# A change to a kernel

A Trainium2 kernel in raw Bass. Each change is traced through the code before it is run; then its result is given, and at the end why.

## The inputs

From the reference program:

~~~python
kernel_name = 'mk_conv_seq_d2_conv_nchw64_dc40f8'
~~~

The reference program's inputs, by name, type and shape:

~~~text
x: float32 [4, 64, 80, 80]
L0_conv_mask: float32 [1, 1, 80, 80]
L1_conv_mask: float32 [1, 1, 80, 80]
~~~

## The kernel

This version passes the check below. Parts that the changes do not touch are left out, as marked.

~~~python
from contextlib import ExitStack
import concourse.bass as bass
from concourse import mybir
F32 = mybir.dt.float32
F16 = mybir.dt.float16
ALU = mybir.AluOpType
ACT = mybir.ActivationFunctionType
AX = mybir.AxisListType
LAYERS, IMAGES, C, SIDE = 2, 4, 64, 80
UNITS = LAYERS * IMAGES
HALF = SIDE // 2
STRIPS, TILES = 3, 14
PITCH = HALF + 2
TW = STRIPS * PITCH
FROWS = TILES + 2
FLEN = FROWS * TW + 4
WRAP = 2 * PITCH
CLEN = TILES * TW + WRAP
GLEN = TW + CLEN
CHUNKS = [(0, 4), (4, 4), (8, 3), (11, 3)]
NK = len(CHUNKS)
ZSCALE = 4096.0
BIG = 1.0e30
FREE = 2
ZFREE = 4
SFREE = 4
EXP_AND_LN = 6
def contextual_attention(nc, x, mask0, mask1, ident, valid, out):
    mid = nc.dram_tensor("mid", (IMAGES, C, SIDE, SIDE), F32, kind="Internal").ap()
    with ExitStack() as ctx:
        def sb(name, shape, dt):
            return ctx.enter_context(nc.sbuf_tensor(name, shape, dt))
        def ps(name, shape):
            return ctx.enter_context(nc.psum_tensor(name, shape, F32))
        def sem(name):
            return ctx.enter_context(nc.semaphore(name))
        G = sb("G", [TW, TILES * GLEN], F32)
        HL = sb("HL", [128, FLEN], F16)
        LH = sb("LH", [128, FLEN], F16)
        H1 = sb("H1", [128, FLEN], F16)
        HV = sb("HV", [128, FLEN], F16)
        XP = sb("XP", [128, TILES * STRIPS, 2 * PITCH], F32)
        Bh = sb("Bh", [TW, TILES * 2 * 128], F16)
        Bl = sb("Bl", [TW, TILES * 2 * 128], F16)
        SQ = sb("SQ", [128, FLEN], F32)
        RB = sb("RB", [TW, TILES * TW], F32)
        BC = sb("BC", [TW, CLEN], F32)
        SH = sb("SH", [TW, SFREE, 4 * TW], F32)
        SHJ = sb("SHJ", [TW, 4 * TW], F32)
        Z = sb("Z", [TW, FREE, 4 * TW], F32)
        Zh = sb("Zh", [TW, ZFREE, 4 * TW], F16)
        Zl = sb("Zl", [TW, ZFREE, 4 * TW], F16)
        BX = sb("BX", [128, FROWS * TW], F32)
        S = BX[0:TW, 0:FREE * 4 * TW].rearrange("p (r n) -> p r n", r=FREE)
        OSB = BX[:, FREE * 4 * TW:].rearrange("p (s w) -> p s w", w=2 * PITCH)
        idn = sb("idn", [128, 128], F32)
        ones = sb("ones", [128, 1], F32)
# ... lines 58 to 62 left out
        nsq = sb("nsq", [TW, TILES], F32)
# ... lines 64 to 68 left out
        R = sb("R", [TW, TILES], F32)
        RA = sb("RA", [TW, UNITS * TILES], F32)
# ... lines 71 to 81 left out
        psM = ps("psM", [128, FREE, 512])
        const_in = sem("const_in")
        cleared = sem("cleared")
        mask_in = sem("mask_in")
        mask_step = sem("mask_step")
        mask_cols = sem("mask_cols")
        mask_ready = sem("mask_ready")
        x_in = sem("x_in")
        h_inner = sem("h_inner")
        h_made = sem("h_made")
        l_inner = sem("l_inner")
        l_made = sem("l_made")
        f_in = sem("f_in")
        box_step = sem("box_step")
        norm_cols = sem("norm_cols")
        r_step = sem("r_step")
        root_made = sem("root_made")
        r_psum = sem("r_psum")
        r_rows = sem("r_rows")
        blk_psum = sem("blk_psum")
# ... lines 102 to 106 left out
        act_gate = sem("act_gate")
        dve_gate = sem("dve_gate")
        pe_gate = sem("pe_gate")
        sp_gate = sem("sp_gate")
        pool_gate = sem("pool_gate")
        neg_made = sem("neg_made")
        s_read = sem("s_read")
# ... lines 114 to 127 left out
        z_used = sem("z_used")
        o_read = sem("o_read")
        stored = sem("stored")
        NB = NK * TILES
        GROUPS = 4
        PAIRS = TILES // 2
        CLEARED = 10
        BOX_STEPS = 5
        R_STEPS = 7
        LSE_STEPS = 6
        def cols(k, wrap=True):
            s0, n = CHUNKS[k]
            return (s0 + 1) * TW, n * TW + (WRAP if wrap and k == NK - 1 else 0)
        def out_parts(k):
            s0, n = CHUNKS[k]
            for j in range(STRIPS):
                q = [TILES * j + s for s in range(s0, s0 + n + (k == NK - 1)) if s > 0 or j == 0]
                for a in range(2):
                    rows = [r for r in q if 1 - a <= r <= HALF - a]
                    if rows:
                        yield a, j, rows[0] - TILES * j - s0, len(rows), rows[0] - 1 + a
        def pair_of(k, i):
            return (i + PAIRS - 2) % PAIRS if k == NK - 1 else i
        def block_groups(i):
            return [g for g in (2 * i, 2 * i + 1) if g < PAIRS]
        N_OUT = [len(list(out_parts(k))) for k in range(NK)]
        N_X = 6
        N_F = 6
        block = ctx.enter_context(nc.Block())
        @block.sync
        def _(sp):
            sp.dma_start(idn[:, :], ident).then_inc(const_in, 16)
            sp.dma_start(vld[:, :], valid).then_inc(const_in, 16)
            for layer, m in enumerate((mask0, mask1)):
                sp.dma_start(G[layer:layer + 1, 0:SIDE * SIDE],
                             m.rearrange("o c h w -> (o c) (h w)")).then_inc(mask_in, 16)
            def load_image(src):
                for a in range(2):
                    rows = src.rearrange("c (h two) w -> two c h w", two=2)[1 - a]
                    v = XP[64 * a:64 * a + 64, :, :].rearrange("p (t j) w -> p j t w", j=STRIPS)
                    for j in range(STRIPS):
                        lo, hi = max(TILES * j, 1 - a), min(TILES * (j + 1), HALF + 1 - a)
                        h = lo - 1 + a
                        sp.dma_start(v[:, j, lo - TILES * j:hi - TILES * j, 1:1 + SIDE],
                                     rows[:, h:h + hi - lo, :]).then_inc(x_in, 16)
            def lay_out_features(u):
                sp.wait_ge(h_made, 2 * (u + 1))
                sp.wait_ge(l_made, 2 * (u + 1))
                up, n = slice(64, 128), FLEN
                for dst, src in ((HL[0:64, :], LH[up, :]), (LH[0:64, :], HL[up, :]),
                                 (H1[0:64, :], LH[up, :]), (H1[up, 0:n - 1], LH[up, 1:n]),
                                 (HV[0:64, :], LH[up, :]), (HV[up, 0:n - TW], LH[up, TW:n])):
                    sp.dma_start(dst, src).then_inc(f_in, 16)
            def store_chunk(u, k, dst):
                sp.wait_ge(o_read, (u * NK + k + 1) * 2 + 2 * FREE)
                v = OSB[:, :, :].rearrange("p (s j) w -> p j s w", j=STRIPS)
                for a, j, s, n, h in out_parts(k):
                    rows = dst.rearrange("c (h two) w -> two c h w", two=2)[1 - a]
                    sp.dma_start(rows[:, h:h + n, :],
                                 v[64 * a:64 * a + 64, j, s:s + n, 1:1 + SIDE]).then_inc(stored, 16)
            def shift(u, k, t, slot):
                c0, n = cols(k)
                i = (u * NK + k) * TILES + t
                sp.wait_ge(y_made, i + 1)
                sp.wait_ge(y1_made, i + 1)
                sp.dma_start(SH[1:TW, slot, 1:n], G[0:TW - 1, bass.ds(t * GLEN + c0, n - 1)]).then_inc(sh_in[slot], 16)
            def shift_strip(u, k):
                c0, n = cols(k)
                c = u * NK + k
                sp.wait_ge(y1_made, (c + 1) * TILES + SFREE)
                sp.sem_inc(sp_gate, 1)
                sp.wait_ge(z_made, c * TILES + 1)
                above = (TILES - 1) * GLEN + c0 - TW
                sp.dma_start(SHJ[PITCH:TW, 0:n], G[0:TW - PITCH, above:above + n]).then_inc(shj_in, 16)
            def free_image(u):
                sp.wait_ge(h_inner, u + 1)
                sp.wait_ge(l_inner, u + 1)
                sp.wait_ge(box_step, u * BOX_STEPS + 1)
                sp.sem_inc(sp_gate, 1)
                sp.wait_ge(blk_psum, (u + 1) * PAIRS)
            def unit(u, dst, more, image):
                for k in range(NK):
                    with sp.Fori(0, PAIRS // 2) as i:
                        for t in range(4):
                            shift(u, k, 4 * i + t, (2 * k + t) % SFREE)
                    for t in (TILES - 2, TILES - 1):
                        shift(u, k, t, (2 * k + t) % SFREE)
                    if k == 0 and more:
                        lay_out_features(u + 1)
                    if k >= 1:
                        store_chunk(u, k - 1, dst)
                    shift_strip(u, k)
                store_chunk(u, NK - 1, dst)
                if image is not None:
                    free_image(u + 1)
                    sp.wait_ge(stored, (u + 1) * sum(N_OUT) * 16 + 16)
                    load_image(image)
            def one(tensor, b):
                return tensor[bass.ds(b, 1)].rearrange("o c h w -> (o c) h w")
            sp.sem_inc(stored, 16)
            sp.wait_ge(cleared, CLEARED)
            load_image(x[0])
            lay_out_features(0)
# ... lines 231 to 240 left out
            unit(UNITS - 1, out[IMAGES - 1], False, None)
            sp.wait_ge(stored, (UNITS * sum(N_OUT) + 1) * 16)
        @block.tensor
        def _(pe):
            pe.sem_inc(z_used, ZFREE)
            pe.wait_ge(const_in, 32)
            pe.wait_ge(cleared, CLEARED)
            pe.wait_ge(mask_step, 6)
            for t in range(TILES):
                last = pe.matmul(psM[0:TW, 0, 2 * t:2 * t + 2], SQ[0:LAYERS, t * TW:(t + 1) * TW],
                                 idn[0:LAYERS, 0:LAYERS], start=True, stop=True)
            last.then_inc(mask_cols, 1)
            pe.wait_ge(mask_ready, 1)
            def norms(u):
                pe.wait_ge(box_step, (u + 1) * BOX_STEPS)
                pe.wait_ge(lse_rows, u * GROUPS + 1)
                for t in range(TILES):
                    for dy in range(3):
                        last = pe.matmul(psM[0:TW, 0, t:t + 1], BX[64:128, (t + dy) * TW:(t + dy + 1) * TW],
                                         ones[64:128, :], start=(dy == 0), stop=(dy == 2))
                last.then_inc(norm_cols, 1)
            def spread(u, col, made, read, start=0):
                for g in range(GROUPS):
                    if g >= 2:
                        pe.wait_ge(read, u * GROUPS + g - 1 + start)
                    for t in range(4 * g, min(4 * g + 4, TILES)):
                        last = pe.matmul(psM[0:TW, g % 2, (t % 4) * TW:(t % 4 + 1) * TW],
                                         col[:, t:t + 1].to_broadcast([TW, TW]), idn[0:TW, 0:TW],
                                         start=True, stop=True)
                    last.then_inc(made, 1)
            def block_group(u, g):
                if g == 0:
                    pe.wait_ge(r_rows, (u + 1) * GROUPS)
                if g >= 2:
                    pe.wait_ge(blk_l, u * PAIRS + g - 1)
                for t in (2 * g, 2 * g + 1):
                    for b in range(2):
                        xt = XP[:, t * STRIPS:(t + 1) * STRIPS, :].rearrange("p r w -> p (r w)")[:, b:2 * TW:2]
                        o = (t % 2 * 2 + b) * 128
                        last = pe.transpose(psM[0:TW, g % 2, o:o + 128], xt, idn[:, :])
                last.then_inc(blk_psum, 1)
            TERMS = [(HL, LH, dy, dx) for dy in range(3) for dx in range(3)]
            TERMS += [(H1, H1, dy, 0) for dy in range(3)]
            TERMS += [(HV, HV, 0, 2), (HL, HL, 2, 2)]
            def score_tile(u, k, t, par, at):
                s0, w = CHUNKS[k]
                stored = 0
                if isinstance(t, int):
                    first = s0 if s0 % 2 == 0 else s0 - 1
                    stored = w if t < s0 else max(0, t // 2 * 2 - s0) if t < s0 + w else 0
                    if stored and (t == first + 2 or (k == NK - 1 and at == 0)):
                        pe.wait_ge(g_read, (u * NK + k) * TILES + at + FREE)
                pe.wait_ge(g_read, (u * NK + k) * TILES + at + 1)
                for i in range(stored):
# ... lines 295 to 297 left out
                for i, (st, mv, dy, dx) in enumerate(TERMS if n else ()):
                    lo = (s0 + stored + dy) * TW + dx
                    last = pe.matmul(psG[0:TW, par, stored * TW:w * TW], st[:, bass.ds((t + dy) * TW + dx, TW)],
                                     mv[:, lo:lo + n], start=(i == 0), stop=(i == len(TERMS) - 1))
                last.then_inc(g_ready, 1)
            def paste_tile(u, k, t, par, order, first=False, end=False):
                n = cols(k)[1]
                z = (u * NK + k) * TILES + order
                pe.wait_ge(zl_made, z + 1 + FREE)
                for b in range(2):
                    for i, (w, m) in enumerate(((Bh, Zh), (Bl, Zh), (Bh, Zl))):
                        last = pe.matmul(psO[:, k % 2, b, 0:n],
                                         w[:, bass.ds((2 * t + b) * 128, 128)], m[:, par, 0:n],
                                         start=first and i == 0, stop=end and i == 2)
                last.then_inc(z_used, 1)
            def step(u, z, v, b, more=True):
                if z is not None:
                    pe.wait_ge(o_read, (u * NK + z + 1) * 2)
                def pair(i, odd):
                    first, end = isinstance(i, int) and i == 0, isinstance(i, int) and i == PAIRS - 1
                    if b is not None:
                        for par in range(FREE):
                            score_tile(v, b, 2 * pair_of(b, i) + par, par, 2 * i + par)
                    if z is not None:
                        slot = 2 * ((z + odd) % 2)
                        paste_tile(u, z, 2 * i + 1, slot, 2 * i, first=first)
                        paste_tile(u, z, 0 if end else 2 * i + 2, slot + 1, 2 * i + 1, end=end)
                    if z is None and b == NK - 1:
                        for g in block_groups(i):
                            block_group(v, g)
                lone = 2 if b is None else min(PAIRS - 1, (sum(CHUNKS[b]) + 3) // 4 * 2)
                for i in range(lone):
                    pair(i, i % 2)
                if lone < PAIRS - 1:
                    with pe.Fori(lone // 2, PAIRS // 2) as i:
                        pair(2 * i, 0)
                        pair(2 * i + 1, 1)
                if z == 0 and more:
                    scales(v)
                pair(PAIRS - 1, 0)
            def scales(v):
                pe.wait_ge(r_step, (v + 1) * R_STEPS)
                spread(v, R, r_psum, r_rows)
            def log_sums(v):
                pe.wait_ge(lse_dve, (v + 1) * LSE_STEPS)
                pe.wait_ge(blk_l, (v + 1) * PAIRS)
                spread(v, lse, lse_psum, lse_rows, 1)
            def unit(u, more):
                if more:
                    norms(u + 1)
                for k in range(NK + 1 if more else NK):
                    if k == 1 and more:
                        pe.wait_ge(f_in, (u + 2) * N_F * 16)
                    step(u, k if k < NK else None, u + 1, k - 1 if k >= 1 and more else None, more)
                if more:
                    log_sums(u + 1)
            norms(0)
            scales(0)
            pe.wait_ge(f_in, N_F * 16)
            for k in range(NK):
                step(0, None, 0, k)
# ... lines 359 to 363 left out
        def _(act):
# ... lines 365 to 371 left out
            def high_features(u):
                act.wait_ge(x_in, (u + 1) * N_X * 16)
                if not (isinstance(u, int) and u == 0):
                    act.wait_ge(f_in, u * N_F * 16)
                    act.wait_ge(g_ready, u * NB)
                act.activation(LH[64:128, TW:TW * (TILES + 1)].rearrange("p (r w) -> p r w", w=PITCH)[:, :, 1:1 + HALF],
                               XP[64:128, :, 1:1 + SIDE:2], ACT.Copy).then_inc(h_inner, 1)
                act.wait_ge(h_inner, u + 1)
                act.activation(LH[64:128, PITCH:TW], LH[64:128, TILES * TW:TILES * TW + 2 * PITCH],
                               ACT.Copy).then_inc(h_made, 1)
                act.activation(LH[64:128, (TILES + 1) * TW:(TILES + 1) * TW + 2 * PITCH], LH[64:128, TW + PITCH:2 * TW],
                               ACT.Copy).then_inc(h_made, 1)
            def read_rows(u, g, rows, made, read):
                act.wait_ge(made, u * GROUPS + g + 1)
                n = min(4, TILES - 4 * g) * TW
                act.activation(rows[:, 4 * g * TW:4 * g * TW + n], psM[0:TW, g % 2, 0:n], ACT.Copy).then_inc(read, 1)
            def high_blocks(u, g):
                if g == 0:
                    act.wait_ge(z_used, u * NB + ZFREE)
                act.wait_ge(blk_psum, u * PAIRS + g + 1)
                act.activation(Bh[:, g * 512:(g + 1) * 512], psM[0:TW, g % 2, :], ACT.Copy).then_inc(blk_h, 1)
            def score_pair(u, k, j):
                c0, n = cols(k, False)
                c = (u * NK + k) * TILES
                for par in range(FREE if k < NK - 1 else 0):
                    t = 2 * j + par
                    act.wait_ge(max_made, c + t + 1)
                    if par == 0 and not (isinstance(u, int) and u == 0):
                        act.wait_ge(z_made, c + t + 1 - NB + TILES + 2)
                    act.activation(G[:, bass.ds(t * GLEN + c0, n)], psG[0:TW, par, 0:n], ACT.Copy).then_inc(g_read, 1)
                act.wait_ge(neg_made, (u * NK + k) * PAIRS + j + 1)
                for par in range(FREE):
# ... lines 404 to 408 left out
                    for m, e in enumerate(parts):
                        last = act.activation(e, e, ACT.Exp, bias=nm[:, bass.ds(k * TILES + t, 1)],
                                              accum_out=sg[:, bass.ds((k + m) * TILES + t, 1)])
                    last.then_inc(s_read, 1)
            def softmax_tile(u, k, t):
                c0, n = cols(k)
                i = (u * NK + k) * TILES + t
                act.wait_ge(arg_made, i + 2)
                act.sem_inc(act_gate, 1)
                y = G[:, bass.ds(t * GLEN + c0, n)]
                act.activation(y, y, ACT.Exp, bias=nb[:, bass.ds(u * TILES + t, 1)]).then_inc(y_made, 1)
            def high_pair(u, k, i, odd):
                n = cols(k)[1]
                z = (u * NK + k) * TILES + 2 * i
                slot = 2 * ((k + odd) % 2)
                act.wait_ge(z_used, z + 2)
                for j in range(2):
                    act.wait_ge(z_made, z + j + 2)
                    act.activation(Zh[:, slot + j, 0:n], Z[:, j, 0:n], ACT.Copy, scale=ZSCALE).then_inc(zh_made, 1)
            def read_out(u, k):
                c = u * NK + k
                n = cols(k)[1]
                act.wait_ge(z_used, (c + 1) * TILES + ZFREE)
                act.wait_ge(stored, (u * sum(N_OUT) + sum(N_OUT[:k]) + 1) * 16)
                for b in range(2):
                    act.activation(OSB[:, 0:n // PITCH, b:b + 2 * HALF + 1:2],
                                   psO[:, k % 2, b, 0:n].rearrange("p (s w) -> p s w", w=PITCH)[:, :, 0:HALF + 1],
                                   ACT.Copy, scale=0.25 / ZSCALE).then_inc(o_read, 1)
            def step(u, z, v, b, more=True):
                if z is None:
                    if b < NK - 1:
                        with act.Fori(0, PAIRS) as i:
                            score_pair(v, b, i)
                        return
                    for i in range(PAIRS):
                        score_pair(v, b, i)
                        for g in block_groups(i):
                            high_blocks(v, g)
                    return
                def pair(i, odd):
                    end = isinstance(i, int) and i == PAIRS - 1
                    if not end:
                        high_pair(u, z, i + 1, odd + 1)
                    elif z + 1 < NK:
                        high_pair(u, z + 1, 0, 0)
                    if z + 1 < NK:
                        softmax_tile(u, z + 1, 2 * i)
                        softmax_tile(u, z + 1, 2 * i + 1)
                    if b is not None:
                        score_pair(v, b, i)
                with act.Fori(0, PAIRS // 2 - 1) as i:
                    pair(2 * i, 0)
                    pair(2 * i + 1, 1)
                if z == 0 and more:
                    scales(v)
                pair(PAIRS - 3, 0)
                pair(PAIRS - 2, 1)
                if z == 0 and more:
                    for g in range(GROUPS):
                        read_rows(v, g, RB, r_psum, r_rows)
                pair(PAIRS - 1, 0)
                read_out(u, z)
            def scales(v):
                act.wait_ge(r_step, v * R_STEPS + 1)
                act.activation(lnn[:, :], nsq[:, :], ACT.Ln).then_inc(root_made, 1)
                act.wait_ge(root_made, 2 * v + 1)
                act.activation(root[:, :], lnn[:, :], ACT.Exp, scale=0.5).then_inc(root_made, 1)
            def log_sums(v):
                act.wait_ge(lse_dve, v * LSE_STEPS + 2)
                act.activation(ed[:, :], df[:, :], ACT.Exp).then_inc(lse_act, 1)
                act.wait_ge(lse_dve, v * LSE_STEPS + 4)
                act.activation(lns[:, :], tot[:, :], ACT.Ln).then_inc(lse_act, 1)
            def unit(u, more):
                for t in range(TILES):
                    if t % 2 == 0 and t // 2 < GROUPS:
                        read_rows(u, t // 2, BC, lse_psum, lse_rows)
                    if t == 2 * GROUPS:
                        act.wait_ge(lse_rows, (u + 1) * GROUPS + 1)
                        act.activation(BC[:, TILES * TW:CLEN], BC[:, PITCH:TW], ACT.Copy).then_inc(lse_wrap, 1)
                    if t == TILES - 4 and more:
                        high_features(u + 1)
                    softmax_tile(u, 0, t)
                high_pair(u, 0, 0, 0)
                for k in range(NK + 1 if more else NK):
                    step(u, k if k < NK else None, u + 1, k - 1 if k >= 1 and more else None, more)
                if more:
                    log_sums(u + 1)
            act.wait_ge(cleared, CLEARED)
            high_features(0)
            scales(0)
            for g in range(GROUPS):
                read_rows(0, g, RB, r_psum, r_rows)
            for k in range(NK):
                step(0, None, 0, k)
            log_sums(0)
            with act.Fori(0, UNITS - 1) as u:
                unit(u, True)
            unit(UNITS - 1, False)
        def box_sums(eng, p0, p1, step, base):
            wide, tall = (TILES + 2) * TW, TILES * TW
            sq, bx = SQ[p0:p1, :], BX[p0:p1, :]
            eng.tensor_tensor(bx[:, 0:wide], sq[:, 0:wide], sq[:, 1:wide + 1], ALU.add).then_inc(step, 1)
            eng.wait_ge(step, base + 1)
            eng.tensor_tensor(bx[:, 0:wide], bx[:, 0:wide], sq[:, 2:wide + 2], ALU.add).then_inc(step, 1)
            eng.wait_ge(step, base + 2)
            eng.tensor_tensor(sq[:, 0:tall], bx[:, 0:tall], bx[:, TW:TW + tall], ALU.add).then_inc(step, 1)
            eng.wait_ge(step, base + 3)
            eng.tensor_tensor(sq[:, 0:tall], sq[:, 0:tall], bx[:, 2 * TW:2 * TW + tall], ALU.add).then_inc(step, 1)
        @block.vector
        def _(dve):
            for tile, value in ((XP[:, :, :], 0.0), (HL[:, :].bitcast(F32), 0.0), (LH[:, :].bitcast(F32), 0.0),
                                (H1[:, :].bitcast(F32), 0.0), (HV[:, :].bitcast(F32), 0.0), (ones[:, :], 1.0),
                                (SH[:, :, :], 0.0), (SHJ[:, :], 0.0)):
                dve.memset(tile, value).then_inc(cleared, 1)
            dve.sem_inc(zl_made, FREE)
            dve.sem_inc(arg_made, 1)
            dve.sem_inc(z_made, 1)
            dve.memset(SQ[0:LAYERS, :], 0.0).then_inc(mask_step, 1)
            dve.wait_ge(mask_in, 32)
            dve.wait_ge(mask_step, 1)
            m = G[0:LAYERS, 0:SIDE * SIDE].rearrange("p (h w) -> p h w", w=SIDE)
            f = SQ[0:LAYERS, 0:FROWS * TW].rearrange("p (r j w) -> p j r w", j=STRIPS, w=PITCH)
            for j in range(STRIPS):
                lo, hi = max(TILES * j - 1, 0), min(TILES * j + TILES + 1, HALF)
                r = lo - (TILES * j - 1)
                last = dve.tensor_copy(f[:, j, r:r + hi - lo, 1:1 + HALF], m[:, 2 * lo:2 * hi:2, 0:SIDE:2])
            last.then_inc(mask_step, 1)
            dve.wait_ge(mask_step, 2)
            box_sums(dve, 0, LAYERS, mask_step, 2)
            dve.memset(G[:, :].rearrange("p (t c) -> p t c", c=GLEN)[:, :, 0:TW], 0.0)
            dve.wait_ge(mask_cols, 1)
            dve.wait_ge(const_in, 32)
            dve.tensor_scalar(mmc[:, :, :], psM[0:TW, 0, 0:LAYERS * TILES].rearrange("p (t l) -> p l t", l=LAYERS),
                              0.0, None, ALU.is_equal).then_inc(mask_ready, 1)
            dve.wait_ge(mask_ready, 1)
            for layer in range(LAYERS):
                last = dve.tensor_tensor(mmc[:, layer, :], mmc[:, layer, :], vld[:, :], ALU.mult)
            last.then_inc(mask_ready, 1)
            dve.wait_ge(mask_ready, 2)
            for u in range(UNITS):
                at = slice(u * TILES, (u + 1) * TILES)
                dve.tensor_scalar(mm20[:, at], mmc[:, u // IMAGES, :], 20.0, None, ALU.mult).then_inc(mask_ready, 1)
                dve.tensor_scalar(nb[:, at], mmc[:, u // IMAGES, :], -1.0, BIG, ALU.add, ALU.mult).then_inc(mask_ready, 1)
            dve.tensor_scalar(big[:, :], vld[:, :], -2.0 * BIG, BIG, ALU.mult, ALU.add).then_inc(mask_ready, 1)
            dve.wait_ge(mask_ready, 2 + 2 * UNITS + 1)
            def low_features(u):
                dve.wait_ge(h_inner, u + 1)
                inner = lambda a: a[64:128, TW:TW * (TILES + 1)].rearrange("p (r w) -> p r w", w=PITCH)[:, :, 1:1 + HALF]
                dve.tensor_tensor(inner(HL), XP[64:128, :, 1:1 + SIDE:2], inner(LH), ALU.subtract).then_inc(l_inner, 1)
                dve.wait_ge(l_inner, u + 1)
                dve.tensor_copy(HL[64:128, PITCH:TW], HL[64:128, TILES * TW:TILES * TW + 2 * PITCH]).then_inc(l_made, 1)
                dve.tensor_copy(HL[64:128, (TILES + 1) * TW:(TILES + 1) * TW + 2 * PITCH],
                                HL[64:128, TW + PITCH:2 * TW]).then_inc(l_made, 1)
            def squared_norms(u):
                dve.wait_ge(norm_cols, u + 1)
                dve.tensor_scalar(nsq[:, :], psM[0:TW, 0, 0:TILES], 1e-8, None, ALU.max).then_inc(r_step, 1)
            def scales(u):
                at = u * R_STEPS
                dve.wait_ge(root_made, 2 * (u + 1))
                dve.reciprocal(rcp[:, :], root[:, :]).then_inc(r_step, 1)
                dve.wait_ge(r_step, at + 2)
                dve.tensor_tensor(quo[:, :], nsq[:, :], rcp[:, :], ALU.mult).then_inc(r_step, 1)
                dve.wait_ge(r_step, at + 3)
                dve.tensor_tensor(nrm2[:, :], quo[:, :], root[:, :], ALU.add).then_inc(r_step, 1)
                dve.wait_ge(r_step, at + 4)
                dve.reciprocal(rcp[:, :], nrm2[:, :]).then_inc(r_step, 1)
                dve.wait_ge(r_step, at + 5)
                mm = mm20[:, bass.ds(u * TILES, TILES)]
                dve.tensor_tensor(R[:, :], rcp[:, :], mm, ALU.mult).then_inc(r_step, 1)
                dve.tensor_tensor(RA[:, bass.ds(u * TILES, TILES)], rcp[:, :], mm, ALU.mult).then_inc(r_step, 1)
            def low_blocks(u, g):
                dve.wait_ge(blk_h, u * PAIRS + g + 1)
                at = slice(g * 512, (g + 1) * 512)
                dve.tensor_tensor(Bl[:, at], psM[0:TW, g % 2, :], Bh[:, at], ALU.subtract).then_inc(blk_l, 1)
            def score_pair(u, k, j):
                s0, w = CHUNKS[k]
                n = w * TW
                c = (u * NK + k) * TILES
                for par in range(FREE):
                    dve.wait_ge(g_ready, c + 2 * j + par + 1)
                    dve.wait_ge(s_read, c + 2 * j + par + 1)
                    dve.sem_inc(dve_gate, 1)
                    dve.tensor_tensor_reduce(S[:, par, 0:n], psG[0:TW, par, 0:n], RB[:, s0 * TW:s0 * TW + n], 1.0, 0.0,
                                             ALU.mult, ALU.max, mx[:, par:par + 1]).then_inc(max_made, 1)
                dve.wait_ge(max_made, c + 2 * j + 2)
                dve.tensor_scalar(nm[:, bass.ds(k * TILES + 2 * pair_of(k, j), 2)], mx[:, :], -1.0, None, ALU.mult).then_inc(neg_made, 1)
                if k == NK - 1:
                    for par in range(FREE):
                        at = (2 * pair_of(k, j) + par) * GLEN + cols(k)[0]
                        dve.tensor_copy(G[:, bass.ds(at, n)], psG[0:TW, par, 0:n]).then_inc(g_read, 1)
            def log_sums(u):
                at = u * LSE_STEPS
                by_tile = lambda a: a.rearrange("p (k t) -> p t k", t=TILES)
                dve.wait_ge(s_read, (u + 1) * NB + FREE)
                last = slice((NK - 1) * TILES, NK * TILES)
                dve.tensor_reduce(nM[:, :], by_tile(nm[:, :]), AX.X, ALU.min).then_inc(lse_dve, 1)
                dve.tensor_tensor(sg[:, last], sg[:, last], sg[:, NK * TILES:], ALU.add)
                dve.wait_ge(lse_dve, at + 1)
                dve.tensor_tensor(df[:, :].rearrange("p (k t) -> p k t", t=TILES),
                                  nM[:, :].unsqueeze(1).to_broadcast([TW, NK, TILES]),
                                  nm[:, :].rearrange("p (k t) -> p k t", t=TILES), ALU.subtract).then_inc(lse_dve, 1)
                dve.wait_ge(lse_act, u * 2 + 1)
                dve.tensor_tensor(df[:, :], ed[:, :], sg[:, 0:NK * TILES], ALU.mult).then_inc(lse_dve, 1)
                dve.wait_ge(lse_dve, at + 3)
                dve.tensor_reduce(tot[:, :], by_tile(df[:, :]), AX.X, ALU.add).then_inc(lse_dve, 1)
                dve.wait_ge(lse_act, u * 2 + 2)
                dve.tensor_tensor(tot[:, :], lns[:, :], nM[:, :], ALU.subtract).then_inc(lse_dve, 1)
                dve.wait_ge(lse_dve, at + 5)
                dve.tensor_tensor(lse[:, :], tot[:, :], big[:, :], ALU.max).then_inc(lse_dve, 1)
            def argument(u, k, t):
                c0, n = cols(k)
                g = G[:, bass.ds(t * GLEN + c0, n)]
                dve.scalar_tensor_tensor(out=g, in0=g, scalar=RA[:, bass.ds(u * TILES + t, 1)], in1=BC[:, c0 - TW:c0 - TW + n],
                                         op0=ALU.mult, op1=ALU.subtract).then_inc(arg_made, 1)
            def sum_pair(u, k, i):
                c0, n = cols(k)
                c = u * NK + k
                end = isinstance(i, int) and i == PAIRS - 1
                dve.wait_ge(y1_made, c * TILES + (TILES if end else 2 * i + 3) + SFREE)
                dve.wait_ge(zh_made, c * TILES + 2 * i + FREE)
                dve.wait_ge(zl_made, c * TILES + 2 * i + FREE)
                for j in range(2):
                    t = 0 if end and j == 1 else 2 * i + 1 + j
                    if end and j == 1:
                        dve.wait_ge(shj_in, (c + 1) * 16)
                        above = SHJ[:, 0:n]
                    else:
                        above = G[:, bass.ds((t - 1) * GLEN + c0 - TW, n)]
                    dve.tensor_tensor(Z[:, j, 0:n], G[:, bass.ds(t * GLEN + c0, n)], above, ALU.add).then_inc(z_made, 1)
            def low_pair(u, k, i, odd):
                n = cols(k)[1]
                slot = 2 * ((k + odd) % 2)
                for j in range(2):
                    dve.wait_ge(zh_made, (u * NK + k) * TILES + 2 * i + j + 1 + FREE)
                    dve.scalar_tensor_tensor(out=Zl[:, slot + j, 0:n], in0=Z[:, j, 0:n], scalar=ZSCALE,
                                             in1=Zh[:, slot + j, 0:n], op0=ALU.mult, op1=ALU.subtract).then_inc(zl_made, 1)
            def step(u, z, v, b, more=True):
                if z is None:
                    if b < NK - 1:
                        with dve.Fori(0, PAIRS) as i:
                            score_pair(v, b, i)
                        return
                    for i in range(PAIRS):
                        score_pair(v, b, i)
                        for g in block_groups(i):
                            low_blocks(v, g)
                    return
                def pair(i, odd):
                    end = isinstance(i, int) and i == PAIRS - 1
                    low_pair(u, z, i, odd)
                    if isinstance(i, int):
                        if not end:
                            sum_pair(u, z, i + 1)
                        elif z + 1 < NK:
                            sum_pair(u, z + 1, 0)
                    else:
                        sum_pair(u, z, i + 1)
                    if z + 1 < NK:
                        argument(u, z + 1, 2 * i)
                        argument(u, z + 1, 2 * i + 1)
                    if b is not None:
                        score_pair(v, b, i)
                with dve.Fori(0, PAIRS // 2 - 1) as i:
                    pair(2 * i, 0)
                    pair(2 * i + 1, 1)
                if z == 0 and more:
                    squared_norms(v)
                pair(PAIRS - 3, 0)
                if z == 0 and more:
                    scales(v)
                pair(PAIRS - 2, 1)
                pair(PAIRS - 1, 0)
            def unit(u, more):
                dve.wait_ge(lse_rows, u * GROUPS + 2)
                dve.wait_ge(wrap_made, u + 1)
                dve.sem_inc(dve_gate, 1)
                for t in range(TILES):
                    argument(u, 0, t)
                sum_pair(u, 0, 0)
                if more:
                    low_features(u + 1)
                dve.wait_ge(lse_wrap, u + 1)
                dve.sem_inc(dve_gate, 1)
                for k in range(NK + 1 if more else NK):
                    if k == 1 and more:
                        dve.wait_ge(r_rows, (u + 2) * GROUPS)
                        dve.sem_inc(dve_gate, 1)
                    step(u, k if k < NK else None, u + 1, k - 1 if k >= 1 and more else None, more)
                if more:
                    log_sums(u + 1)
# ... lines 699 to 708 left out
            unit(UNITS - 1, False)
        @block.gpsimd
        def _(pool):
            for tile in (SQ[64:128, :], BX[64:128, :]):
                pool.memset(tile, 0.0).then_inc(cleared, 1)
            pool.sem_inc(y1_made, SFREE)
            def squares(u):
                at = u * BOX_STEPS
                if not (isinstance(u, int) and u == 0):
                    pool.wait_ge(norm_cols, u)
                pool.wait_ge(x_in, (u + 1) * N_X * 16)
                pool.sem_inc(pool_gate, 1)
                f = XP[64:128, :, 1:1 + SIDE:2]
                pool.tensor_tensor(SQ[64:128, TW:TW * (TILES + 1)].rearrange("p (r w) -> p r w", w=PITCH)[:, :, 1:1 + HALF],
                                   f, f, ALU.mult).then_inc(box_step, 1)
                pool.wait_ge(box_step, at + 1)
                pool.sem_inc(pool_gate, 1)
                pool.tensor_copy(SQ[64:128, PITCH:TW], SQ[64:128, TILES * TW:TILES * TW + 2 * PITCH]).then_inc(box_step, 1)
                pool.tensor_copy(SQ[64:128, (TILES + 1) * TW:(TILES + 1) * TW + 2 * PITCH],
                                 SQ[64:128, TW + PITCH:2 * TW]).then_inc(box_step, 1)
                wide = FROWS * TW
                sq, bx = SQ[64:128, :], BX[64:128, :]
                pool.wait_ge(box_step, at + 3)
                if not (isinstance(u, int) and u == 0):
                    pool.wait_ge(s_read, u * NB + FREE)
                    pool.sem_inc(pool_gate, 1)
                pool.tensor_tensor(bx[:, 0:wide], sq[:, 0:wide], sq[:, 1:wide + 1], ALU.add).then_inc(box_step, 1)
                pool.wait_ge(box_step, at + 4)
                pool.tensor_tensor(bx[:, 0:wide], bx[:, 0:wide], sq[:, 2:wide + 2], ALU.add).then_inc(box_step, 1)
            def wrap(u):
                pool.wait_ge(g_read, u * NB + TILES + FREE)
                pool.sem_inc(pool_gate, 1)
                g = G[:, :].rearrange("p (t c) -> p t c", c=GLEN)
                pool.tensor_copy(g[:, :, GLEN - WRAP:GLEN], g[:, :, TW + PITCH:2 * TW]).then_inc(wrap_made, 1)
            def sum_y1(u, k, t, j, i):
                c0, n = cols(k)
                slot = (2 * k + j) % SFREE
                pool.wait_ge(sh_in[slot], (u * (NB // SFREE) + (k * TILES + j) // SFREE + i + 1) * 16)
                g = G[:, bass.ds(t * GLEN + c0, n)]
                pool.tensor_tensor(g, g, SH[:, slot, 0:n], ALU.add).then_inc(y1_made, 1)
            def unit(u, more, image):
                for k in range(NK):
                    with pool.Fori(0, PAIRS // 2) as i:
                        for j in range(4):
                            sum_y1(u, k, 4 * i + j, j, i)
                    for j in range(2):
                        sum_y1(u, k, TILES - 2 + j, j, PAIRS // 2)
                if more:
                    pool.wait_ge(y1_made, (u + 1) * NB + SFREE)
                    pool.wait_ge(z_made, (u + 1) * NB + 1)
                    wrap(u + 1)
                if image:
                    pool.wait_ge(wrap_made, u + 2)
                    squares(u + 2)
                    pool.wait_ge(box_step, (u + 3) * BOX_STEPS)
                    pool.sem_inc(pool_gate, 1)
            pool.wait_ge(cleared, CLEARED)
            squares(0)
            pool.wait_ge(box_step, BOX_STEPS)
            pool.sem_inc(pool_gate, 1)
            wrap(0)
            pool.wait_ge(wrap_made, 1)
            squares(1)
            pool.wait_ge(box_step, 2 * BOX_STEPS)
            pool.sem_inc(pool_gate, 1)
            with pool.Fori(0, UNITS - 2) as u:
                unit(u, True, True)
            unit(UNITS - 2, True, False)
            unit(UNITS - 1, False, False)
def kernel(x, L0_conv_mask, L1_conv_mask):
# ... lines 779 to 791 left out
    ins = [nc.dram_tensor(n, a.shape, mybir.dt.from_np(a.dtype), kind="ExternalInput").ap() for n, a in arrays.items()]
    out = nc.dram_tensor("out", (IMAGES, C, SIDE, SIDE), F32, kind="ExternalOutput").ap()
# ... lines 794 to 796 left out
~~~

## The check

Each version is built for the chip and then run in the instruction-level simulator with its race detector on. The run must end, and the outputs must be finite and agree with the reference within bounds. A version can fail by a data race, a semaphore race, a deadlock, NaN or inf, wrong values, a read of memory that it has not written, or a refusal by the build. The simulator fills memory that was never written with NaN and refuses most reads of bytes that still belong to an earlier tile.

## Change 1, to the kernel above

~~~diff
--- before.py
+++ after.py
@@ -14,6 +14,7 @@
 TW = STRIPS * PITCH
 FROWS = TILES + 2
 FLEN = FROWS * TW + 4
+HT = TILES // 2
 WRAP = 2 * PITCH
 CLEN = TILES * TW + WRAP
 GLEN = TW + CLEN
@@ -92,6 +93,7 @@
         l_inner = sem("l_inner")
         l_made = sem("l_made")
         f_in = sem("f_in")
+        sq_made = sem("sq_made")
         box_step = sem("box_step")
         norm_cols = sem("norm_cols")
         r_step = sem("r_step")
@@ -131,8 +133,9 @@
         NB = NK * TILES
         GROUPS = 4
         PAIRS = TILES // 2
-        CLEARED = 10
-        BOX_STEPS = 5
+        CLEARED = 11
+        SQ_STEPS = 4
+        BOX_STEPS = 2
         R_STEPS = 7
         LSE_STEPS = 6
         def cols(k, wrap=True):
@@ -202,7 +205,7 @@
             def free_image(u):
                 sp.wait_ge(h_inner, u + 1)
                 sp.wait_ge(l_inner, u + 1)
-                sp.wait_ge(box_step, u * BOX_STEPS + 1)
+                sp.wait_ge(sq_made, (u + 1) * SQ_STEPS)
                 sp.sem_inc(sp_gate, 1)
                 sp.wait_ge(blk_psum, (u + 1) * PAIRS)
             def unit(u, dst, more, image):
@@ -250,14 +253,15 @@
                 last = pe.matmul(psM[0:TW, 0, 2 * t:2 * t + 2], SQ[0:LAYERS, t * TW:(t + 1) * TW],
                                  idn[0:LAYERS, 0:LAYERS], start=True, stop=True)
             last.then_inc(mask_cols, 1)
-            pe.wait_ge(mask_ready, 1)
+            pe.wait_ge(mask_ready, 2)
             def norms(u):
                 pe.wait_ge(box_step, (u + 1) * BOX_STEPS)
                 pe.wait_ge(lse_rows, u * GROUPS + 1)
                 for t in range(TILES):
+                    p0, row = (0, t) if t < HT else (64, t - HT)
                     for dy in range(3):
-                        last = pe.matmul(psM[0:TW, 0, t:t + 1], BX[64:128, (t + dy) * TW:(t + dy + 1) * TW],
-                                         ones[64:128, :], start=(dy == 0), stop=(dy == 2))
+                        last = pe.matmul(psM[0:TW, 0, t:t + 1], BX[p0:p0 + 64, (row + dy) * TW:(row + dy + 1) * TW],
+                                         ones[p0:p0 + 64, :], start=(dy == 0), stop=(dy == 2))
                 last.then_inc(norm_cols, 1)
             def spread(u, col, made, read, start=0):
                 for g in range(GROUPS):
@@ -326,8 +330,12 @@
                         for g in block_groups(i):
                             block_group(v, g)
                 lone = 2 if b is None else min(PAIRS - 1, (sum(CHUNKS[b]) + 3) // 4 * 2)
+                if z == 0 and more:
+                    lone = 4
                 for i in range(lone):
                     pair(i, i % 2)
+                if z == 0 and more:
+                    norms(v)
                 if lone < PAIRS - 1:
                     with pe.Fori(lone // 2, PAIRS // 2) as i:
                         pair(2 * i, 0)
@@ -343,8 +351,6 @@
                 pe.wait_ge(blk_l, (v + 1) * PAIRS)
                 spread(v, lse, lse_psum, lse_rows, 1)
             def unit(u, more):
-                if more:
-                    norms(u + 1)
                 for k in range(NK + 1 if more else NK):
                     if k == 1 and more:
                         pe.wait_ge(f_in, (u + 2) * N_F * 16)
@@ -381,6 +387,16 @@
                                ACT.Copy).then_inc(h_made, 1)
                 act.activation(LH[64:128, (TILES + 1) * TW:(TILES + 1) * TW + 2 * PITCH], LH[64:128, TW + PITCH:2 * TW],
                                ACT.Copy).then_inc(h_made, 1)
+            def squares(u):
+                act.wait_ge(x_in, (u + 1) * N_X * 16)
+                if not (isinstance(u, int) and u == 0):
+                    act.wait_ge(box_step, u * BOX_STEPS)
+                act.sem_inc(act_gate, 1)
+                for p, at, strip, n in ((0, TW, 0, (HT + 1) * STRIPS), (64, 0, (HT - 1) * STRIPS, (HT + 1) * STRIPS),
+                                        (0, PITCH, (TILES - 1) * STRIPS, STRIPS - 1),
+                                        (64, (HT + 1) * TW, 1, STRIPS - 1)):
+                    act.activation(SQ[p:p + 64, at:at + n * PITCH].rearrange("p (r w) -> p r w", w=PITCH)[:, :, 1:1 + HALF],
+                                   XP[64:128, strip:strip + n, 1:1 + SIDE:2], ACT.Square).then_inc(sq_made, 1)
             def read_rows(u, g, rows, made, read):
                 act.wait_ge(made, u * GROUPS + g + 1)
                 n = min(4, TILES - 4 * g) * TW
@@ -459,9 +475,9 @@
                 with act.Fori(0, PAIRS // 2 - 1) as i:
                     pair(2 * i, 0)
                     pair(2 * i + 1, 1)
+                pair(PAIRS - 3, 0)
                 if z == 0 and more:
                     scales(v)
-                pair(PAIRS - 3, 0)
                 pair(PAIRS - 2, 1)
                 if z == 0 and more:
                     for g in range(GROUPS):
@@ -473,37 +489,42 @@
                 act.activation(lnn[:, :], nsq[:, :], ACT.Ln).then_inc(root_made, 1)
                 act.wait_ge(root_made, 2 * v + 1)
                 act.activation(root[:, :], lnn[:, :], ACT.Exp, scale=0.5).then_inc(root_made, 1)
-            def log_sums(v):
+            def log_sums(v, image):
                 act.wait_ge(lse_dve, v * LSE_STEPS + 2)
                 act.activation(ed[:, :], df[:, :], ACT.Exp).then_inc(lse_act, 1)
                 act.wait_ge(lse_dve, v * LSE_STEPS + 4)
                 act.activation(lns[:, :], tot[:, :], ACT.Ln).then_inc(lse_act, 1)
-            def unit(u, more):
+                if image:
+                    squares(v + 1)
+            def unit(u, more, image):
                 for t in range(TILES):
                     if t % 2 == 0 and t // 2 < GROUPS:
                         read_rows(u, t // 2, BC, lse_psum, lse_rows)
                     if t == 2 * GROUPS:
                         act.wait_ge(lse_rows, (u + 1) * GROUPS + 1)
                         act.activation(BC[:, TILES * TW:CLEN], BC[:, PITCH:TW], ACT.Copy).then_inc(lse_wrap, 1)
-                    if t == TILES - 4 and more:
+                    if t == 6 and more:
                         high_features(u + 1)
                     softmax_tile(u, 0, t)
                 high_pair(u, 0, 0, 0)
                 for k in range(NK + 1 if more else NK):
                     step(u, k if k < NK else None, u + 1, k - 1 if k >= 1 and more else None, more)
                 if more:
-                    log_sums(u + 1)
+                    log_sums(u + 1, image)
             act.wait_ge(cleared, CLEARED)
+            act.wait_ge(mask_ready, 1)
+            squares(0)
             high_features(0)
             scales(0)
             for g in range(GROUPS):
                 read_rows(0, g, RB, r_psum, r_rows)
             for k in range(NK):
                 step(0, None, 0, k)
-            log_sums(0)
-            with act.Fori(0, UNITS - 1) as u:
-                unit(u, True)
-            unit(UNITS - 1, False)
+            log_sums(0, True)
+            with act.Fori(0, UNITS - 2) as u:
+                unit(u, True, True)
+            unit(UNITS - 2, True, False)
+            unit(UNITS - 1, False, False)
         def box_sums(eng, p0, p1, step, base):
             wide, tall = (TILES + 2) * TW, TILES * TW
             sq, bx = SQ[p0:p1, :], BX[p0:p1, :]
@@ -518,7 +539,7 @@
         def _(dve):
             for tile, value in ((XP[:, :, :], 0.0), (HL[:, :].bitcast(F32), 0.0), (LH[:, :].bitcast(F32), 0.0),
                                 (H1[:, :].bitcast(F32), 0.0), (HV[:, :].bitcast(F32), 0.0), (ones[:, :], 1.0),
-                                (SH[:, :, :], 0.0), (SHJ[:, :], 0.0)):
+                                (SH[:, :, :], 0.0), (SHJ[:, :], 0.0), (SQ[0:64, :], 0.0)):
                 dve.memset(tile, value).then_inc(cleared, 1)
             dve.sem_inc(zl_made, FREE)
             dve.sem_inc(arg_made, 1)
@@ -537,20 +558,21 @@
             box_sums(dve, 0, LAYERS, mask_step, 2)
             dve.memset(G[:, :].rearrange("p (t c) -> p t c", c=GLEN)[:, :, 0:TW], 0.0)
             dve.wait_ge(mask_cols, 1)
+            dve.memset(SQ[0:LAYERS, :], 0.0).then_inc(mask_ready, 1)
             dve.wait_ge(const_in, 32)
             dve.tensor_scalar(mmc[:, :, :], psM[0:TW, 0, 0:LAYERS * TILES].rearrange("p (t l) -> p l t", l=LAYERS),
                               0.0, None, ALU.is_equal).then_inc(mask_ready, 1)
-            dve.wait_ge(mask_ready, 1)
+            dve.wait_ge(mask_ready, 2)
             for layer in range(LAYERS):
                 last = dve.tensor_tensor(mmc[:, layer, :], mmc[:, layer, :], vld[:, :], ALU.mult)
             last.then_inc(mask_ready, 1)
-            dve.wait_ge(mask_ready, 2)
+            dve.wait_ge(mask_ready, 3)
             for u in range(UNITS):
                 at = slice(u * TILES, (u + 1) * TILES)
                 dve.tensor_scalar(mm20[:, at], mmc[:, u // IMAGES, :], 20.0, None, ALU.mult).then_inc(mask_ready, 1)
                 dve.tensor_scalar(nb[:, at], mmc[:, u // IMAGES, :], -1.0, BIG, ALU.add, ALU.mult).then_inc(mask_ready, 1)
             dve.tensor_scalar(big[:, :], vld[:, :], -2.0 * BIG, BIG, ALU.mult, ALU.add).then_inc(mask_ready, 1)
-            dve.wait_ge(mask_ready, 2 + 2 * UNITS + 1)
+            dve.wait_ge(mask_ready, 3 + 2 * UNITS + 1)
             def low_features(u):
                 dve.wait_ge(h_inner, u + 1)
                 inner = lambda a: a[64:128, TW:TW * (TILES + 1)].rearrange("p (r w) -> p r w", w=PITCH)[:, :, 1:1 + HALF]
@@ -671,12 +693,12 @@
                 with dve.Fori(0, PAIRS // 2 - 1) as i:
                     pair(2 * i, 0)
                     pair(2 * i + 1, 1)
+                pair(PAIRS - 3, 0)
                 if z == 0 and more:
                     squared_norms(v)
-                pair(PAIRS - 3, 0)
+                pair(PAIRS - 2, 1)
                 if z == 0 and more:
                     scales(v)
-                pair(PAIRS - 2, 1)
                 pair(PAIRS - 1, 0)
             def unit(u, more):
                 dve.wait_ge(lse_rows, u * GROUPS + 2)
@@ -684,9 +706,9 @@
                 dve.sem_inc(dve_gate, 1)
                 for t in range(TILES):
                     argument(u, 0, t)
-                sum_pair(u, 0, 0)
                 if more:
                     low_features(u + 1)
+                sum_pair(u, 0, 0)
                 dve.wait_ge(lse_wrap, u + 1)
                 dve.sem_inc(dve_gate, 1)
                 for k in range(NK + 1 if more else NK):
@@ -712,29 +734,16 @@
             for tile in (SQ[64:128, :], BX[64:128, :]):
                 pool.memset(tile, 0.0).then_inc(cleared, 1)
             pool.sem_inc(y1_made, SFREE)
-            def squares(u):
-                at = u * BOX_STEPS
+            def row_sums(u):
+                n = (HT + 2) * TW
                 if not (isinstance(u, int) and u == 0):
                     pool.wait_ge(norm_cols, u)
-                pool.wait_ge(x_in, (u + 1) * N_X * 16)
+                    pool.wait_ge(s_read, u * NB + FREE)
+                pool.wait_ge(sq_made, (u + 1) * SQ_STEPS)
                 pool.sem_inc(pool_gate, 1)
-                f = XP[64:128, :, 1:1 + SIDE:2]
-                pool.tensor_tensor(SQ[64:128, TW:TW * (TILES + 1)].rearrange("p (r w) -> p r w", w=PITCH)[:, :, 1:1 + HALF],
-                                   f, f, ALU.mult).then_inc(box_step, 1)
-                pool.wait_ge(box_step, at + 1)
-                pool.sem_inc(pool_gate, 1)
-                pool.tensor_copy(SQ[64:128, PITCH:TW], SQ[64:128, TILES * TW:TILES * TW + 2 * PITCH]).then_inc(box_step, 1)
-                pool.tensor_copy(SQ[64:128, (TILES + 1) * TW:(TILES + 1) * TW + 2 * PITCH],
-                                 SQ[64:128, TW + PITCH:2 * TW]).then_inc(box_step, 1)
-                wide = FROWS * TW
-                sq, bx = SQ[64:128, :], BX[64:128, :]
-                pool.wait_ge(box_step, at + 3)
-                if not (isinstance(u, int) and u == 0):
-                    pool.wait_ge(s_read, u * NB + FREE)
-                    pool.sem_inc(pool_gate, 1)
-                pool.tensor_tensor(bx[:, 0:wide], sq[:, 0:wide], sq[:, 1:wide + 1], ALU.add).then_inc(box_step, 1)
-                pool.wait_ge(box_step, at + 4)
-                pool.tensor_tensor(bx[:, 0:wide], bx[:, 0:wide], sq[:, 2:wide + 2], ALU.add).then_inc(box_step, 1)
+                pool.tensor_tensor(BX[:, 0:n], SQ[:, 0:n], SQ[:, 1:n + 1], ALU.add).then_inc(box_step, 1)
+                pool.wait_ge(box_step, u * BOX_STEPS + 1)
+                pool.tensor_tensor(BX[:, 0:n], BX[:, 0:n], SQ[:, 2:n + 2], ALU.add).then_inc(box_step, 1)
             def wrap(u):
                 pool.wait_ge(g_read, u * NB + TILES + FREE)
                 pool.sem_inc(pool_gate, 1)
@@ -759,16 +768,16 @@
                     wrap(u + 1)
                 if image:
                     pool.wait_ge(wrap_made, u + 2)
-                    squares(u + 2)
+                    row_sums(u + 2)
                     pool.wait_ge(box_step, (u + 3) * BOX_STEPS)
                     pool.sem_inc(pool_gate, 1)
             pool.wait_ge(cleared, CLEARED)
-            squares(0)
+            row_sums(0)
             pool.wait_ge(box_step, BOX_STEPS)
             pool.sem_inc(pool_gate, 1)
             wrap(0)
             pool.wait_ge(wrap_made, 1)
-            squares(1)
+            row_sums(1)
             pool.wait_ge(box_step, 2 * BOX_STEPS)
             pool.sem_inc(pool_gate, 1)
             with pool.Fori(0, UNITS - 2) as u:
~~~

### Trace

1. Hunks in diff order.
- `HT = 7`; new semaphore `sq_made`; `CLEARED` 10→11, `SQ_STEPS = 4`, `BOX_STEPS` 5→2.
- `free_image` waits on `sq_made` instead of `box_step`.
- PE: `mask_ready` wait 1→2; `norms` reads `BX` on partitions 0:64 for t<7 and 64:128 otherwise; `norms(v)` moves from the head of `unit` into `step` z=0, after four pairs.
- ACT: new `squares` (`XP`→`SQ`), called at the start and in `log_sums`; `scales` one pair later; `high_features` at t=6; `image` argument.
- DVE: memset of `SQ[0:64]`, then of `SQ[0:LAYERS]` after the mask; `mask_ready` thresholds +1; `squared_norms` and `scales` one pair later; `low_features` before `sum_pair`.
- Pool: `squares` becomes `row_sums` on 128 partitions.

2. Constants: TW=126, PITCH=42, FROWS=16, FLEN=2020. `cleared` gets 9 from DVE and 2 from Pool, so 11 agrees. `row_sums` width n = 9*126 = 1134, reading SQ up to column 1135 < 2020. `BX` is 2016 wide. `S` is `BX[0:126, 0:1008]` and `OSB` is `BX[:, 1008:]`.

3. Do the four Squares lay out the right cells?
- (0, 126, strip 0, 24): partitions 0–63, columns 126–1133, tiles 0–7 as rows 1–8.
- (64, 0, strip 18, 24): partitions 64–127, columns 0–1007, tiles 6–13, the former rows 7–14.
- (0, 42, strip 39, 2): columns 42–125, the former row 0 from `TILES * TW`.
- (64, 1008, strip 1, 2): columns 1008–1091, the former row 15 from strips 1 and 2.

All are disjoint. In `norms`, t=0 reads rows 0–2 and t=6 rows 6–8 of the lower half; t=7 reads rows 0–2 of the upper half, formerly 7–9; t=13 reads 6–8, formerly 13–15. The lower half lacks column 1135 of old row 9, used only in the sum at column 1133, position 41 of a strip. Column 1132 adds 1132–1134, all pads. An image column's window starts at position 0–39, so position 41 carries no image window. The `vld` contents are not printed, but its factor in `mmc` exists for such positions. Layout holds.

4. Are pads and unwritten bytes defined? `SQ[0:64]` is zeroed whole by DVE, `SQ[64:128]` by Pool. The mask work dirties `SQ[0:2]`; `dve.memset(SQ[0:LAYERS, :], 0.0).then_inc(mask_ready, 1)` re-zeroes it after `mask_cols`, when PE has read it. ACT waits `mask_ready` 1 before `squares(0)`. DVE's `box_sums` also writes `BX[0:2]`; its end is `mask_step` 6, then PE, `mask_cols`, memset, ACT, `sq_made`, Pool. So `row_sums(0)` follows it.

5. `mask_ready`: increments are memset, is_equal, mult, then 17 more. Waits 2, 3 and 3+16+1=20 match. PE's wait of 2 covers is_equal's read of `psM` bank 0. ACT's wait of 1 is met first by the memset, since VectorE's queue is strict FIFO.

6. Is the memset of `SQ[0:64]` ordered before the first memset of `SQ[0:LAYERS]`? Both are on DVE, with only `sem_inc` lines between and no wait. It is a write after a write with the same value 0.0. The Trainium skill gives ScalarE, VectorE and GpSimd queues as strict FIFO; its stale case for Vector is a read after a write, which this is not. The later copy waits `mask_step` 1. Values cannot differ, but a detector that demands a semaphore inside one engine could object; the printed code puts waits even on such pairs. This remains a risk.

7. `SQ` reuse. `squares(u)` waits `box_step` u*2, all earlier `row_sums`. Pool waits `sq_made` (u+1)*4. u=0: 4; u=1: box 2, then 8; u=7: box 14, then 32. ACT calls squares 0, 1, then 2–7 through `log_sums(u+1, image)` for u=0..5. Eight calls, eight `row_sums`.

8. `BX` against `S` and `OSB`, now on partitions 0–63 too. Before writing, `row_sums(u+2)` waits `norm_cols` u+2 and `s_read` (u+2)*NB+2. The removed `x_in` wait was what covered the stores from `OSB`; it survives through `sq_made`, since ACT's `squares` waits `x_in` (u+3)*96 and SP loads that image only after `stored`. After norms, DVE writes `S` only once `r_rows` (u+2)*4 holds, and ACT's `read_out(u,0)` comes after its own `scales` and `read_rows`. Both follow `norm_cols`. Closed.

9. `XP` reuse: `free_image(u+1)` waits `sq_made` (u+2)*4, so squares of image u+1 have read it. Can ACT stall forever in `squares(u+2)`? It needs image u+2, hence `h_inner`, `l_inner`, `blk_psum` (u+2)*7 and the stores of unit u. All come from ACT instructions already issued before, or from engines not needing a later one. The prologue's load of image 1 is in unseen lines; the old Pool waited for the same load.

10. Step 0 cycle test. PE runs pairs 0–3, `norms`, pairs 4 and 5, `scales`, pair 6: `lone=4`, Fori(2,3) covers 4, 5. DVE runs 0–4, `squared_norms`, 5, `scales`, 6. ACT runs 0–4, `scales`, 5, `read_rows`, 6.
- ACT pair 4 issues high_pair 5, needing `z_used` c*14+12, with 4 preset: PE tiles 0–7, pairs 0–3. Met.
- Its `z_made` comes from DVE pair 4's sum_pair(5), before `squared_norms`.
- DVE pair 5 uses high_pair 5, issued before ACT `scales`.
- PE pair 5 needs DVE low_pair 5, before DVE `scales`; PE `scales` then waits `r_step`, produced from ACT's roots.
- ACT pair 5 needs PE pair 4 (`z_used` c*14+14), after norms only.

No cycle appears. `psM` bank 0 is free there: `lse_rows` (v*4+1) covers its readers, and block transposes run only in the last step.

11. `low_features` before `sum_pair`: it waits `h_inner`, from ACT at t=6, which needs arguments DVE already issued, plus `x_in`, `f_in`, `g_ready` and `lse_psum` of earlier work. SP's feature layout follows the k=0 shifts. No loop.

12. Operands. Square reads partitions 64:128 and writes 0:64, quadrant-aligned starts; each operand takes its own start partition. Square is filler in activation sets by the Trainium skill's table page. Pool takes both inputs from partition 0. `ones[p0:p0+64]` matches `BX` in rows.

13. In `norms`, t=6 uses rows 0–63 and t=7 rows 64–127, both into `psM` bank 0. The Trainium skill's PSUM page says different row tiles must not write one bank at the same time and that software must order them; no wait stands between them. On silicon that is a hazard. Whether the simulator overlaps row tiles is not shown; PE issue is one queue, MATMULs complete in program order, and output columns differ.

14. Weighing: values, counts and waits close. The riskiest new access is the 128-partition write of `BX` over `S` and `OSB`, closed by `pool.wait_ge(s_read, u * NB + FREE)` and the `sq_made`→`x_in`→`stored` chain. Two possible objections remain, the row-tile writes into one bank and the unwaited DVE memsets, and both would count as data races. Neither is certain on every schedule, so a pass is the likelier forecast.

Verdict before the run: it passes the check (chance of passing: 66 in 100).

### Result

The version failed with a data race.

~~~text
RaceCondition: Single-core race (core 0)
WRITE(SQ) without proper synchronization with prior op WRITE(SQ) which is DVE instruction #9, but this WRITE is only synchronized with DVE instructions through #0.
Prior Instruction I-9076 : DVE Memset out=[dt.float32@SQ_set:[[2020, 64], [1, 2020]]] mode=Const constant=0  update:S[cleared]++1
Current Instruction I-9080 : DVE Memset out=[dt.float32@SQ_set:[[2020, 2], [1, 2020]]] mode=Const constant=0  update:S[mask_step]++1
~~~

## Trying a fix

Step 6 of the trace named this pair: I-9076, DVE instruction #9, zeroes `SQ[0:64, :]` and raises `cleared`; I-9080 rewrites two of its partitions unwaited. The repair must wait for all 11 increments, since 9 could include Pool's two.

~~~diff
--- before.py
+++ after.py
@@ -545,4 +545,5 @@
             dve.sem_inc(arg_made, 1)
             dve.sem_inc(z_made, 1)
+            dve.wait_ge(cleared, CLEARED)
             dve.memset(SQ[0:LAYERS, :], 0.0).then_inc(mask_step, 1)
             dve.wait_ge(mask_in, 32)
~~~

The wait counts nine DVE and two Pool increments, so the `SQ[0:64, :]` memset has completed before the overlapping write. Pool's two memsets wait on nothing, so no cycle arises and no count changes. The later `SQ[0:LAYERS, :]` memset is already ordered through `mask_step`, PE and `mask_cols`. The remaining risk is a fault in the moved norms or reused `BX` that this early stop hid; a pass is likelier. Chance of passing: 82 in 100.

The patched version failed with a data race.

~~~text
PsumBankConflict: PSUM bank conflict (core 0): PE WRITE(psM) and the earlier PE WRITE(psM) both use PSUM bank 6, partitions 0-31, and nothing orders them: the earlier instruction is PE instruction #35 and engine PE is only synchronized with PE instructions through #14. PSUM collision: two Tensor Engine matmuls from different row tiles (stationary operands at SBUF partitions 0 and 64, tiling mode 64x128) write the same PSUM bank quadrant (partitions 0-125 and 0-125) without ordering. The PE array runs different row tiles of one tiling mode concurrently; on trn2 this is NRT error 1004 (PSUM_COLLISION) at 4 or more fp32 columns per matmul and silently wrong sums at 1-2 columns. Order the two with a semaphore wait, or put them on different banks. (neuron-cc's scheduler fences such pairs, in a pass concourse does not run; Tile serializes the accesses to each PSUM bank.)
[cut]
~~~

### A second try, on top of the first

The first fault is gone; a second that it hid now shows, the one step 13 of the trace named. PE instructions #1 to #14 are the mask matmuls. `norms(0)` then issues seven tiles of three matmuls from partition 0, #15 to #35; tile 7 follows from partition 64, set off by `p0, row = (0, t) if t < HT else (64, t - HT)`. Both write `psM[0:TW, 0, ...]`, the message's bank 6, with nothing between. Queue order is insufficient across row tiles of one tiling mode that write the same PSUM bank quadrant. PE must wait once for tile HT - 1 before changing halves. Moving the upper half to another bank would need a second clear bank and a read of both banks in `squared_norms`. The next `psM` writes, in `spread`, already wait on `r_step`, behind `norm_cols`. The message's tail is cut.

~~~diff
--- before.py
+++ after.py
@@ -95,4 +95,5 @@
         f_in = sem("f_in")
         sq_made = sem("sq_made")
+        low_norms = sem("low_norms")
         box_step = sem("box_step")
         norm_cols = sem("norm_cols")
@@ -263,4 +264,7 @@
                         last = pe.matmul(psM[0:TW, 0, t:t + 1], BX[p0:p0 + 64, (row + dy) * TW:(row + dy + 1) * TW],
                                          ones[p0:p0 + 64, :], start=(dy == 0), stop=(dy == 2))
+                    if t == HT - 1:
+                        last.then_inc(low_norms, 1)
+                        pe.wait_ge(low_norms, u + 1)
                 last.then_inc(norm_cols, 1)
             def spread(u, col, made, read, start=0):
~~~

PE now waits until the last partition 0 matmul has finished before the first one from partition 64, in every `norms(u)`. The new semaphore has one increment and one wait per call on the same engine, so its count is u + 1 and no cycle can form; `norm_cols` keeps its counts. Later faults in the loop, not yet reached by the check, remain possible, but the chains around `BX`, `SQ` and `psM` recount cleanly. Chance of passing: 85 in 100.

The patched version passed the check.

The run confirms that the two waits together satisfy this check; the patched version was not run on a chip. The first wait orders the two clears of `SQ` and only quiets the check, since both store 0.0. The second separates the row tiles in the shared bank, a pair that by the message can give silently wrong sums on trn2. Given up is any overlap between the two halves of `norms` on the PE array. No other printed place needs the same repair.

## Why change 1 failed

Row tiles: by the Trainium skill's PSUM page, matmuls from different row tiles must not write one bank and quadrant at the same time, and software must order them. Before the change, every matmul in `norms` read partitions 64 to 127, a single row tile.

Clears: the first message shows that, for the check, queue order alone does not order two overlapping DVE writes. Before the change, Pool cleared only `SQ[64:128, :]`, so the `SQ[0:LAYERS, :]` memset was DVE's first write there. Both clears store 0.0, and the mask copy, the next writer, waits on `mask_step`; the objection below is to this pair of clears alone.

On a chip. Only the checker objects to this; by the code and the pages no harm to the result on a chip follows (not run).

The trace in hindsight. Step 6 found the pair of clears and the missing wait and named the detector's objection as a risk; step 14 then weighed it as uncertain. That values cannot differ is not what a race detector tests. The printed code showed the rule at work: `dve.wait_ge(mask_step, 1)` stands between the `SQ[0:LAYERS, :]` memset and the mask copy, two writes of `SQ` by one engine.

Step 13 found the second fault, then weighed program-order completion and different output columns against it. Neither helps: the page's rule is per bank and quadrant, and matmuls that complete in order can still overlap. The second run shows that the check tests this too. Step 14's "Neither is certain on every schedule" fails for both, since the lack of a wait is fixed in the program text. Its "values, counts and waits close" fails too, since the check wanted two more waits.

Step 3 has a slip. Column 1132 is position 40 of its strip, an image column, so "all pads" is false; its conclusion stands, since windows start at positions 0 to 39.

Step 8 is off by one image: for `row_sums(u+2)` the later DVE wait is `r_rows` (u+3)*4 and the later read-out is that of unit u+1. Its conclusion stands. Step 12 calls Square a filler function, but the ScalarE page's list of fillers names relu, copy, identity and abs.

To carry over. When a change adds a write to an SBUF buffer, this check wants a later write to any of the same bytes to be ordered after its completion, also between two DVE instructions; when it splits matmuls of one tiling mode over row tiles, make a matmul wait for the completion of those from another row tile that write the same PSUM bank and quadrant, or put them on different banks. Queue order satisfied the check in neither case.
